# A change to a kernel

A Trainium2 kernel in raw Bass. Each change is traced through the code before it is run; then its result is given, and at the end why.

## The inputs

From the reference program:

~~~python
kernel_name = 'mk_decoder_postln_d1_seqx_r4_3c8a14'
~~~

The reference program's inputs, by name, type and shape:

~~~text
x: float32 [16, 128, 256]
ctx_1024: float32 [16, 128, 256]
L0_attn_wq: float32 [16, 256, 16]
L0_attn_bq: float32 [16, 1, 16]
L0_attn_wk: float32 [16, 256, 16]
L0_attn_bk: float32 [16, 1, 16]
L0_attn_wv: float32 [16, 256, 16]
L0_attn_bv: float32 [16, 1, 16]
L0_attn_wo: float32 [256, 256]
L0_attn_bo: float32 [256]
L0_xattn_w: float32 [256]
L0_xattn_u: float32 [256]
L0_ffn_Wg: float32 [8, 256]
L0_ffn_W1: float32 [8, 256, 1024]
L0_ffn_b1: float32 [8, 1024]
L0_ffn_W2: float32 [8, 1024, 256]
L0_ffn_b2: float32 [8, 256]
~~~

## The kernel

This version passes the check below. Parts that the changes do not touch are left out, as marked.

~~~python
import itertools
from contextlib import ExitStack
import concourse.bass as bass
from concourse import mybir
F32 = mybir.dt.float32
F32R = mybir.dt.float32r
F16 = mybir.dt.float16
BF16 = mybir.dt.bfloat16
ALU = mybir.AluOpType
ACT = mybir.ActivationFunctionType
AX_X = mybir.AxisListType.X
P = 128
EPS = 1e-5
def decoder_layer(nc, x, ctx_in, wq, wk, wv, wo, cols, bv, bo, wg, w1, b1, w2, b2, out):
    B, S, D = x.shape
    E, _, F = w1.shape
    H = 16
    DH = D // H
    C = D // P
    HC = H // C
    HQ = HC // 2
    FC = F // P
    G = FC // 2
    PAIR = 2
    NPAIR = B // PAIR
    TOK = PAIR * S
    BOTH = 2 * TOK
    VW = DH + 1
    QUADS = PAIR * C * 2
    UNITS = PAIR * C
    PW = C * F // G
    assert S == P and C == 2 and DH == 16 and BOTH == 512 and NPAIR * PAIR == B
    assert len(JOIN) == NPAIR and len(BEGIN) == NPAIR + 1
    VISITS = JOIN[-1] + E
    KEPT = range(E, JOIN[-2] + E)
    def active(n):
        return [p for p in range(NPAIR) if JOIN[p] <= n < JOIN[p] + E]
    def ring(n):
        return sorted(active(n), key=lambda p: p % 3)
    def units(n):
        return FC if len(active(n)) == 2 else G
    def items(n):
        m = units(n)
        order = [("U", u) for u in range(LAG)]
        for u in range(LAG, m):
            order += [("D", u - LAG), ("U", u)]
        return order + [("D", u) for u in range(m - LAG, m)]
    def splits(n, k):
        table = SPLIT_TWO if len(active(n)) == 2 else SPLIT_ONE
        return [(n + d, i, q) for d, i, q in table.get(k, []) if n + d < VISITS and n + d not in KEPT]
    def loads(n, k):
        table = LOAD_TWO if len(active(n)) == 2 else LOAD_ONE
        return [(n + d, i, q) for d, i, q in table.get(k, []) if n + d in KEPT]
    FIRST_UNIT = list(itertools.accumulate((units(n) for n in range(VISITS)), initial=0))
    FIRST_ITEM = list(itertools.accumulate((len(items(n)) for n in range(VISITS)), initial=0))
    EVACUATED = list(itertools.accumulate((PAIR * len(active(n)) for n in range(VISITS)), initial=0))
    def last_reader(n, q):
        return FIRST_UNIT[n] + (q + 1) * (units(n) // G) - 1
    def steps(item):
        return [(p, s) for p in range(1, NPAIR + 1) for s in range(STEPS if p < NPAIR else GATE_STEP[-1] + 1)
                if BEGIN[p] + s * LENGTH[p] // STEPS == item]
    with ExitStack() as ctx:
        def sb(name, shape, dt=F32):
            return ctx.enter_context(nc.sbuf_tensor(name, shape, dt))
        def sem(name):
            return ctx.enter_context(nc.semaphore(name))
        ident = sb("ident", [P, P])
        head_mask = sb("head_mask", [P, HC])
        ramp = sb("ramp", [P, S])
        ones = sb("ones", [P, S])
        proj_hi = sb("proj_hi", [P, 4, C, D], F32R)
        proj_lo = sb("proj_lo", [P, 4, C, D], F32R)
# ... lines 73 to 94 left out
        q_hi = sb("q_hi", [P, C, PAIR * S], F32R)
        q_lo = sb("q_lo", [P, C, PAIR * S], F32R)
        k_both = sb("k_both", [P, 2, C, PAIR * S])
        k_hi = sb("k_hi", [P, C, PAIR * S], F32R)
        kd = sb("kd", [P, 2, PAIR, HC, S], F32R)
        v_all = sb("v_all", [P, PAIR, D])
        v_cat = sb("v_cat", [P, PAIR, H, 3 * VW], BF16)
        v_hi, v_mid, v_lo = (v_cat[:, :, :, i * VW:(i + 1) * VW] for i in range(3))
        pv_sum = sb("pv_sum", [P, 2, HC, VW])
        neg_max = sb("neg_max", [P, QUADS, HQ])
        probs = sb("probs", [P, 2, 2, HQ, S])
# ... lines 106 to 138 left out
        h_hi = sb("h_hi", [P, HALF, BOTH], F32R)
        h_lo = sb("h_lo", [P, HALF, BOTH], F32R)
        acc = sb("acc", [P, 2, PAIR, D])
        projections = w_raw[:, RAW - 4:RAW].rearrange("p i (c d) -> p i c d", c=C)
        w1h = w1_hi[:].rearrange("p (c f) -> p c f", c=C)
        w1l = w1_lo[:].rearrange("p (c f) -> p c f", c=C)
        w2h = w2_hi[:].rearrange("p (c d) -> p c d", c=FC)
        w2l = w2_lo[:].rearrange("p (c d) -> p c d", c=FC)
        scan_a, scan_b = inc_a, inc_b
        mix = exp_k[:]
        up_ps = [ctx.enter_context(nc.psum_tensor(f"up_ps{i}", [P, BOTH], F32)) for i in range(2)]
        down_ps = [ctx.enter_context(nc.psum_tensor(f"down_ps{i}", [P, 512], F32)) for i in range(2)]
        bank = [ctx.enter_context(nc.psum_tensor(f"bank{i}", [P, 512], F32)) for i in range(4)]
        def piece(w, i, q):
            if i == 0:
                return w[:].rearrange("p (c f) -> p c f", c=C)[:, :, q * F // G:(q + 1) * F // G]
            return w[:].rearrange("p (c d) -> p c d", c=FC)[:, q * FC // G:(q + 1) * FC // G, :]
        w_parts = nc.dram_tensor("w_parts", [E, 2, 2, G, P, PW], F32, kind="Internal").ap()
        def by_piece(t, i):
            return t.rearrange("p (c f) -> p c f", c=C if i == 0 else FC // G)
        def raw(m, i):
            return w_raw[:, m % RAW].rearrange("p (c f) -> p c f", c=C if i == 0 else FC // G)
        def turn_of(n):
            return n if n < E else n - len(KEPT)
        def sequence(n, i, q):
            return 2 * G * turn_of(n) + ORDER.index((i, q))
        def by_chunk(t):
            return t[:].rearrange("p (c n) -> p c n", c=C)
        def by_head(t):
            return t[:].rearrange("p (h t) -> p h t", h=HQ)
        def by_tile(t):
            return t[:].rearrange("p (j d) -> p j d", j=PAIR)
        def by_cjt(t):
            return t[:].rearrange("p (c j t) -> p c j t", c=C, j=PAIR)
        consts_loaded = sem("consts_loaded")
        masks_made = sem("masks_made")
        proj_loaded = [sem(f"proj_loaded{i}") for i in range(2)]
        proj_hi_ready = sem("proj_hi_ready")
        proj_ready = sem("proj_ready")
        decay_ready = sem("decay_ready")
        dve_setup = sem("dve_setup")
        act_setup = sem("act_setup")
        x_loaded = sem("x_loaded")
        ctx_loaded = sem("ctx_loaded")
        xt_ps = sem("xt_ps")
# ... lines 184 to 190 left out
        k_hi_ready = sem("k_hi_ready")
        k_rest_ready = sem("k_rest_ready")
        kd_ready = sem("kd_ready")
        first_keys_ready = sem("first_keys_ready")
        v_step = sem("v_step")
        scores_ps = sem("scores_ps")
        max_ready = sem("max_ready")
        shifted = sem("shifted")
# ... lines 199 to 259 left out
        CONSTS = 10
        def first(p):
            return p == 0
        def route_bank(b, i):
            return down_ps[1] if first(b) else bank[2 + i]
        def score_banks(p, u):
            return (bank, up_ps, down_ps, up_ps)[u] if first(p) else bank
        def turned(p, u):
            return down_ps if first(p) and u % 2 else bank[2:4]
        first_keys = [t[:].rearrange("p g (a t) -> p (g a) t", t=S).rearrange("p (j h) t -> p j h t", j=PAIR)
                      for t in (h_hi, h_lo)]
        def keys(p, c, j, heads):
            if first(p) and c == 1:
                return [t[:, j, heads, :] for t in first_keys]
            return kd[:, 0, j, heads, :], kd[:, 1, j, heads, :]
        def values_by_head(t):
            return t[:].rearrange("p j (h e) -> p j h e", h=H)
        block = ctx.enter_context(nc.Block())
        @block.sync
        def _(sp):
            def load_x(p):
                sp.wait_ge(xt_ps, p)
                sp.wait_ge(x_bo_ready, p)
                sp.dma_start(x_in[:], x[PAIR * p:PAIR * (p + 1)].rearrange("j s d -> s j d")).then_inc(x_loaded, 16)
            def load_ctx(p):
                sp.wait_ge(ctx_t_ps, p)
                sp.dma_start(ctx_sb[:], ctx_in[PAIR * p:PAIR * (p + 1)].rearrange("j s d -> s j d")).then_inc(ctx_loaded, 16)
# ... lines 287 to 302 left out
            def keep(n, i, q):
                sp.wait_ge((w1_ready, w2_ready)[i], G * n + q + 1)
                for part, t in enumerate(((w1_hi, w1_lo), (w2_hi, w2_lo))[i]):
                    sp.dma_start(by_piece(w_parts[n, i, part, q], i), piece(t, i, q).bitcast(F32)).then_inc(kept[i][q], 16)
            def load_kept(n, i, q):
                sp.wait_ge(kept[i][q], 16 * 2 * E)
                sp.wait_ge((up_done, down_done)[i], last_reader(n - 1, q) + 1)
                for part, t in enumerate(((w1_hi, w1_lo), (w2_hi, w2_lo))[i]):
                    sp.dma_start(piece(t, i, q).bitcast(F32), by_piece(w_parts[n % E, i, part, q], i)).then_inc(kept_loaded[i][q], 16)
            def store(p):
                sp.wait_ge(out_ready, p + 1)
                sp.dma_start(out[PAIR * p:PAIR * (p + 1)].rearrange("j s d -> s j d"), acc[:, p % 2]).then_inc(stored, 16)
# ... lines 315 to 359 left out
        def _(pe):
            def product(ps, hi, lo, rhs_hi, rhs_lo, first=True, last=True):
                nc.tensor.matmul(ps, hi, rhs_hi, start=first, stop=False)
                nc.tensor.matmul(ps, hi, rhs_lo, start=False, stop=False)
                return nc.tensor.matmul(ps, lo, rhs_hi, start=False, stop=last)
            def project(ps, which, c):
                for kc in range(C):
                    cols = slice(c * P, (c + 1) * P)
                    mm = product(ps, proj_hi[:, which, kc, cols], proj_lo[:, which, kc, cols],
                                 xt_hi[:, kc, :], xt_lo[:, kc, :], kc == 0, kc == C - 1)
                return mm
            def project_rows(ps, which, j):
                for kc in range(C):
                    rows = slice(j * S, (j + 1) * S)
                    mm = product(ps, xt_hi[:, kc, rows], xt_lo[:, kc, rows],
                                 proj_hi[:, which, kc, :], proj_lo[:, which, kc, :], kc == 0, kc == C - 1)
                return mm
            def turn(dst, src):
                for c in range(C):
                    for j in range(PAIR):
                        mm = nc.tensor.transpose(dst[:, c, j * S:(j + 1) * S], src[:, j, c * P:(c + 1) * P], ident[:])
                return mm
            def scores(p, u):
                c, j = divmod(u, PAIR)
                if first(p) and u == 2:
                    pe.wait_ge(first_keys_ready, 1)
                rows = slice(j * S, (j + 1) * S)
                if u == 2 and not first(p):
                    pe.wait_ge(att_ready, UNITS * p + 2)
                for i in range(2):
                    if u == 0 or u == 2 and not first(p):
                        pe.wait_ge(kd_ready, i + 1 if first(p) else 2 * C * p + (2 * c + i - 1))
                    if u % 2 and not first(p):
                        pe.wait_ge(shifted, QUADS * p + (2 * u - 1 + i))
                    if u == 3 and first(p):
                        pe.wait_ge(shifted, 3 + i)
                    keys_hi, keys_lo = keys(p, c, j, slice(i * HQ, (i + 1) * HQ))
                    product(by_head(score_banks(p, u)[i]), q_hi[:, c, rows], q_lo[:, c, rows],
                            keys_hi, keys_lo).then_inc(scores_ps, 1)
            def turn_probs(p, u):
                if u == 0 and not first(p):
                    pe.wait_ge(x2_ready, p)
                if u == 1 and first(p):
                    pe.wait_ge(shifted, 6)
                for i in range(2):
                    g = 2 * u + i
                    pe.wait_ge(probs_ready, QUADS * p + (g + 1))
                    for h in range(HQ):
                        mm = nc.tensor.transpose(by_head(turned(p, u)[i])[:, h, :], probs[:, u % 2, i, h, :], ident[:])
                    mm.then_inc(pt_ps, 1)
            def weigh_values(p, u):
                c, j = divmod(u, PAIR)
                if u == 0:
                    pe.wait_ge(v_step, 5 * (p + 1))
                if u % 2 == 0 and not first(p):
                    pe.wait_ge(shifted, QUADS * p + (2 * u + 4))
                if first(p) and u < 2:
                    pe.wait_ge(shifted, 2)
                if first(p) and u >= 2:
                    pe.wait_ge(att_ready, u - 1)
                for i in range(2):
                    pe.wait_ge(pt_ready, QUADS * p + (2 * u + i + 1))
                    for h in range(HQ):
                        slot = i * HQ + h
# ... lines 424 to 427 left out
                        mm = nc.tensor.matmul(ps[:, 0:2 * VW], lo, v_cat[:, j, head, 0:2 * VW], start=False, stop=True,
                                              skip_group_check=True)
                    mm.then_inc(pv_ps, 1)
            def attend(p, s):
                if s == X_STEP:
                    pe.wait_ge(x_loaded, 16 * (p + 1))
                    turn(by_chunk(bank[0]), x_in).then_inc(xt_ps, 1)
                if s == QK_STEP:
                    if first(p):
                        pe.wait_ge(proj_ready, 2)
                    else:
                        pe.wait_ge(ctx_t_ready, p)
                    pe.wait_ge(xt_ready, p + 1)
                    project(by_chunk(bank[2])[:, 0, :], 1, 0)
                    project(by_chunk(bank[2])[:, 1, :], 1, 1).then_inc(k_ps, 1)
                    project(by_chunk(bank[1])[:, 0, :], 0, 0)
                    project(by_chunk(bank[1])[:, 1, :], 0, 1).then_inc(q_ps, 1)
                if s == V_STEP:
                    if first(p):
                        pe.wait_ge(proj_ready, 4)
                    elif p > 1:
                        pe.wait_ge(x2_biased, p)
                    project_rows(by_tile(bank[3])[:, 0, :], 2, 0)
                    project_rows(by_tile(bank[3])[:, 1, :], 2, 1).then_inc(v_ps, 1)
                if s == SCORE_STEP[0]:
                    pe.wait_ge(q_ready, p + 1)
                    if not first(p):
                        pe.wait_ge(exps_ready, p)
                for u in range(UNITS):
                    if s == SCORE_STEP[u]:
                        scores(p, u)
                    if s == TURN_STEP[u]:
                        turn_probs(p, u)
                    if s == VALUE_STEP[u]:
                        weigh_values(p, u)
                if s == ATT_STEP:
                    pe.wait_ge(att_ready, UNITS * (p + 1))
                    turn(by_chunk(bank[2]), att).then_inc(att_t_ps, 1)
                if s == WO_STEP:
                    pe.wait_ge(att_t_ready, p + 1)
                    project_rows(by_tile(bank[3])[:, 0, :], 3, 0)
                    project_rows(by_tile(bank[3])[:, 1, :], 3, 1).then_inc(wo_ps, 1)
                if s == CTX_STEP:
                    pe.wait_ge(ctx_loaded, 16 * (p + 1))
                    turn(by_chunk(bank[1]), ctx_sb).then_inc(ctx_t_ps, 1)
                if s == Y1_STEP:
                    pe.wait_ge(y1_ready, p + 1)
                    turn(by_chunk(bank[0]), y1).then_inc(y1t_ps, 1)
                if s == BACK_STEP:
                    pe.wait_ge(mix_ready, p + 1)
                    for j in range(PAIR):
                        for c in range(C):
                            mm = nc.tensor.transpose(by_tile(bank[2])[:, j, c * P:(c + 1) * P], mix[:, c, j, :], ident[:])
                    mm.then_inc(x2_ps, 1)
            def route(b, part):
                if part == 0:
# ... lines 484 to 501 left out
                if part == 4:
                    pe.wait_ge(gate_all_ready, b + 1)
                    for t in range(PAIR):
                        mm = nc.tensor.transpose(route_bank(b, 0)[0:3 * E, t * S:(t + 1) * S],
                                                 gate_all[:, t].rearrange("p k e -> p (k e)").bitcast(F32), ident[:])
                    mm.then_inc(gate_t_ps, 1)
                if part == 5:
                    pe.wait_ge(gate_t_ready, b + 1)
                    if first(b):
                        pe.wait_ge(dve_setup, DVE_SETUP)
                    for t in range(PAIR):
                        mm = nc.tensor.matmul(by_tile(route_bank(b, 1))[:, t, :], gate_t[:, t * S:(t + 1) * S], b2_all[:], start=True, stop=True)
                    mm.then_inc(b2_ps, 1)
            def tokens(t, kc, n):
                at = [p % 3 for p in ring(n)]
                if len(at) == 1:
                    return t[:, kc, at[0], :]
                return t[:, kc, at[0]:at[1] + 1:at[1] - at[0], :]
            def weights(n, i, q):
                if n in KEPT:
                    pe.wait_ge(kept_loaded[i][q], 16 * 2 * (n - E + 1))
                else:
                    pe.wait_ge((w1_ready, w2_ready)[i], G * turn_of(n) + q + 1)
            def up(n, u):
# ... lines 526 to 531 left out
                if unit >= 2:
                    pe.wait_ge(gelu_done, unit - 1)
                if units(n) == FC:
                    cols = slice(u * P, (u + 1) * P)
                    for kc in range(C):
                        mm = product(up_ps[unit % 2][:].rearrange("p (a t) -> p a t", a=2), w1h[:, kc, cols], w1l[:, kc, cols],
                                     tokens(x2t_hi, kc, n), tokens(x2t_lo, kc, n), kc == 0, kc == C - 1)
                else:
                    for k in range(2):
                        cols = slice((2 * u + k) * P, (2 * u + k + 1) * P)
                        for kc in range(C):
                            mm = product(up_ps[unit % 2][:, k * TOK:(k + 1) * TOK], w1h[:, kc, cols], w1l[:, kc, cols],
                                         tokens(x2t_hi, kc, n), tokens(x2t_lo, kc, n), kc == 0, kc == C - 1)
                mm.then_inc(up_done, 1)
            def down(n, u):
                unit = FIRST_UNIT[n] + u
                if u == 0 and n > 0:
                    pe.wait_ge(added, EVACUATED[n])
                weights(n, 1, u * G // units(n))
                pe.wait_ge(h_ready, unit + 1)
                pairs = len(active(n))
                for k in range(2 // pairs):
                    c = u if pairs == 2 else 2 * u + k
                    for a in range(pairs):
                        for j in range(PAIR):
# ... lines 557 to 561 left out
                            mm = nc.tensor.matmul(ps, lo, w2h[:, c, :], start=False, stop=c == FC - 1 and j == PAIR - 1,
                                                  skip_group_check=True)
                mm.then_inc(down_done, 1)
            pe.wait_ge(masks_made, MASKS)
            for s in FIRST_ORDER:
                attend(0, s)
# ... lines 568 to 586 left out
        def _(act):
            def attend(p, s):
                if s == X_STEP:
                    act.wait_ge(xt_ps, p + 1)
                    nc.scalar.activation(xt_hi[:], by_chunk(bank[0]), ACT.Copy).then_inc(xt_hi_ready, 1)
                if s == QK_STEP:
                    act.wait_ge(k_ps, p + 1)
                    for dst in (k_both[:, 0], k_hi):
                        for c in range(C):
                            a = nc.scalar.activation(dst[:, c, :], by_chunk(bank[2])[:, c, :], ACT.Identity,
                                                     bias=bqk[:, 1, c:c + 1])
                    a.then_inc(k_hi_ready, 1)
                    act.wait_ge(q_ps, p + 1)
                    for dst in (q_all, q_hi):
                        for c in range(C):
                            a = nc.scalar.activation(dst[:, c, :], by_chunk(bank[1])[:, c, :], ACT.Identity,
                                                     bias=bq_scaled[:, c:c + 1], scale=DH ** -0.5)
                    a.then_inc(q_hi_ready, 1)
                    if first(p):
                        act.wait_ge(masks_made, MASKS)
                        act.wait_ge(k_rest_ready, 1)
                        for h in range(HC):
                            for part, t in enumerate(first_keys):
                                a = nc.scalar.activation(t[:, :, h, :], k_both[:, part, 1, :].rearrange("p (j t) -> p j t", j=PAIR),
                                                         ACT.Copy, scale=head_mask[:, h:h + 1])
                        a.then_inc(first_keys_ready, 1)
                for u in range(UNITS):
                    if s == EXP_STEP[u]:
                        for i in range(2):
                            act.wait_ge(shifted, QUADS * p + (2 * u + i + 1))
                            nc.scalar.activation(probs[:, u % 2, i], probs[:, u % 2, i], ACT.Exp).then_inc(probs_ready, 1)
                    if s == TURN_STEP[u]:
                        for i in range(2):
                            g = 2 * u + i
                            act.wait_ge(pt_ps, QUADS * p + (g + 1))
                            if u > 1:
                                act.wait_ge(pv_ps, QUADS * p + (g - 3))
                            nc.scalar.activation(pt_hi[:, u % 2, i], by_head(turned(p, u)[i]), ACT.Copy).then_inc(pt_hi_ready, 1)
                if s == ATT_STEP:
                    act.wait_ge(att_t_ps, p + 1)
                    nc.scalar.activation(xt_hi[:], by_chunk(bank[2]), ACT.Copy).then_inc(att_hi_ready, 1)
                if s == CTX_STEP:
                    act.wait_ge(ctx_t_ps, p + 1)
                    nc.scalar.activation(ctx_t[:], by_cjt(bank[1]), ACT.Copy).then_inc(ctx_t_ready, 1)
                if s == XEXP_STEP:
                    act.wait_ge(y1t_ps, p + 1)
                    k = by_cjt(bank[0])
                    nc.scalar.activation(inc_b[:, :, :, 2:S], k[:, :, :, 1:S - 1], ACT.Exp, scale=-1.0).then_inc(exp_minus_ready, 1)
                    nc.scalar.activation(exp_k[:], k, ACT.Exp)
                    for c in range(C):
                        nc.scalar.activation(exp_uk[:, c], k[:, c], ACT.Exp, bias=wu[:, 1, c:c + 1])
                    a = nc.scalar.activation(y1t[:], k, ACT.Copy)
                    a.then_inc(exps_ready, 1)
            def route(b, part):
                if part == 0:
                    for c in range(C):
                        act.wait_ge(x2t_ps, C * b + (c + 1))
                        nc.scalar.activation(x2t_hi[:, c, b % 3, :], bank[c][:, 0:TOK], ACT.Copy).then_inc(x2t_hi_ready, 1)
                if part == 3:
                    act.wait_ge(route_step, 5 * b + 3)
                    nc.scalar.activation(route_exps[:], logits[:], ACT.Exp).then_inc(route_exp, 1)
                if part == 4:
                    act.wait_ge(gate_t_ps, b + 1)
                    nc.scalar.activation(gate_t[:], route_bank(b, 0)[0:3 * E, 0:TOK], ACT.Copy).then_inc(gate_t_ready, 1)
            def hidden_hi(n, u):
                unit = FIRST_UNIT[n] + u
                act.wait_ge(gelu_done, unit + 1)
                if unit >= HALF:
                    act.wait_ge(down_done, unit - HALF + 1)
                nc.scalar.activation(h_hi[:, unit % HALF, :], h_all[:, unit % HALL, :], ACT.Copy).then_inc(h_hi_ready, 1)
            def hidden(n, u):
                unit, e = FIRST_UNIT[n] + u, n % E
                act.wait_ge(up_done, unit + 1)
                if unit >= HALL:
                    act.wait_ge(h_ready, unit - HALL + 1)
                for k in range(FC // units(n)):
                    col, wide = e * FC + u * FC // units(n) + k, BOTH * units(n) // FC
                    a = nc.scalar.activation(h_all[:, unit % HALL, k * wide:(k + 1) * wide],
                                             up_ps[unit % 2][:, k * wide:(k + 1) * wide],
                                             ACT.Gelu_apprx_tanh, bias=b1_all[:, col:col + 1])
                a.then_inc(gelu_done, 1)
            def split_hi(n, i, q):
                m = sequence(n, i, q)
                act.wait_ge(raw_loaded[m % RAW], 16 * (m // RAW + 1))
                if i == 1 and n > 0:
                    act.wait_ge(down_done, last_reader(n - 1, q) + 1)
                if 0 < n < E:
                    act.wait_ge(kept[i][q], 16 * 2 * n)
                nc.scalar.activation(piece((w1_hi, w2_hi)[i], i, q), raw(m, i), ACT.Copy)\
                    .then_inc((w1_hi_ready, w2_hi_ready)[i], 1)
            def split_projection(i):
                nc.scalar.activation(proj_hi[:, i], projections[:, i], ACT.Copy).then_inc(proj_hi_ready, 1)
# ... lines 679 to 716 left out
        def _(dve):
            def low(dst, src, hi):
                return nc.vector.tensor_tensor(dst, src, hi.bitcast(F32), ALU.subtract)
            def moments_of(src, which, step, base):
                tiles = len(src)
                for j in range(tiles):
                    i = nc.vector.bn_stats(stats[:, j, :], src[j])
                i.then_inc(step, 1)
                dve.wait_ge(step, 2 * base + 1)
                nc.vector.tensor_copy(spare[:, which:which + 1], stats[:, 0, 1:2])
                for j in range(tiles):
                    i = nc.vector.bn_aggr(moments[:, which, j, :], stats[:, j, :])
                i.then_inc(step, 1)
            def norm(src, dst, which, rstd_done, base):
                dve.wait_ge(rstd_done, base + 1)
                for j in range(len(src)):
                    i = nc.vector.tensor_scalar(dst[j], src[j], moments[:, which, j, 0:1], rstd[:, which, j:j + 1],
                                                ALU.subtract, ALU.mult)
                return i
            def diagonal(p, c, part):
                if c == 0 and part == 0:
                    dve.wait_ge(k_rest_ready, p + 1)
                if c > 0 and part == 0:
                    dve.wait_ge(scores_ps, QUADS * p + 2 * PAIR * c)
                for h in (2 * part, 2 * part + 1):
                    i = nc.vector.tensor_scalar(kd[:, :, :, h, :], k_both[:, :, c, :].rearrange("p a (j t) -> p a j t", j=PAIR),
                                                head_mask[:, h:h + 1], None, ALU.mult)
                if h % HQ == HQ - 1:
                    i.then_inc(kd_ready, 1)
            def scan(i, state, inc):
                for c in range(C):
                    for j in range(PAIR):
                        o = nc.vector.tensor_tensor_scan(state[:, c, j, :], decay_row[:, i, c, :], inc[:, c, j, :],
                                                         0.0, ALU.mult, ALU.add)
                return o
            def attend(p, s):
# ... lines 753 to 755 left out
                if s == QK_STEP + 1:
                    dve.wait_ge(k_hi_ready, p + 1)
                    low(k_both[:, 1], k_both[:, 0], k_hi[:]).then_inc(k_rest_ready, 1)
                    dve.wait_ge(q_hi_ready, p + 1)
                    low(q_lo[:], q_all[:], q_hi[:]).then_inc(q_ready, 1)
                for c in range(C):
                    for part in range(HC // 2):
                        if s == DIAGONAL_STEP[c][part] and not (first(p) and c == 1):
                            diagonal(p, c, part)
                if s == V_STEP:
                    dve.wait_ge(v_ps, p + 1)
                    for j in range(PAIR):
                        i = nc.vector.tensor_tensor(v_all[:, j], by_tile(bank[3])[:, j], bv_all[:], ALU.add)
                    i.then_inc(v_step, 1)
                for u in range(UNITS):
                    c, j = divmod(u, PAIR)
                    if s == SCORE_STEP[u]:
                        for i in range(2):
                            g = 2 * u + i
                            dve.wait_ge(scores_ps, QUADS * p + (g + 1))
                            nc.vector.tensor_reduce(neg_max[:, g, :], by_head(score_banks(p, u)[i]), AX_X, ALU.max,
                                                    negate=True).then_inc(max_ready, 1)
                        for i in range(2):
                            g = 2 * u + i
                            dve.wait_ge(max_ready, QUADS * p + (g + 1))
                            if u >= 2:
                                dve.wait_ge(pt_ps, QUADS * p + (g - 3))
                            nc.vector.tensor_tensor(probs[:, u % 2, i], by_head(score_banks(p, u)[i]),
                                                    neg_max[:, g, :].rearrange("p (h a) -> p h a", a=1).to_broadcast([P, HQ, S]),
                                                    ALU.add).then_inc(shifted, 1)
                    if s == TURN_STEP[u]:
                        for i in range(2):
                            g = 2 * u + i
                            dve.wait_ge(pt_hi_ready, QUADS * p + (g + 1))
                            nc.vector.tensor_tensor(pt_lo[:, u % 2, i], by_head(turned(p, u)[i]), pt_hi[:, u % 2, i], ALU.subtract)\
                                .then_inc(pt_ready, 1)
                    if s == VALUE_STEP[u]:
                        dve.wait_ge(pv_ps, QUADS * p + (2 * u + 2))
                        parts = bank[u % 2][:, 0:HC * 3 * VW].rearrange("p (h k e) -> p h e k", h=HC, k=3)
                        rows = pv_sum[:, u % 2]
                        nc.vector.tensor_reduce(rows, parts, AX_X, ALU.add).then_inc(pv_summed, 1)
                        dve.wait_ge(pv_summed, UNITS * p + (u + 1))
                        nc.vector.reciprocal(inv_sum[:, u, :], rows[:, :, DH]).then_inc(inv_ready, 1)
                        dve.wait_ge(inv_ready, UNITS * p + (u + 1))
                        nc.vector.tensor_tensor(att[:, j, c * P:(c + 1) * P].rearrange("p (h e) -> p h e", h=HC), rows[:, :, 0:DH],
                                                inv_sum[:, u, :].rearrange("p (h a) -> p h a", a=1).to_broadcast([P, HC, DH]),
                                                ALU.mult).then_inc(att_ready, 1)
                if s == ATT_STEP:
                    dve.wait_ge(att_hi_ready, p + 1)
                    low(xt_lo[:], by_chunk(bank[2]), xt_hi[:]).then_inc(att_t_ready, 1)
                if s == WO_STEP:
                    dve.wait_ge(wo_ps, p + 1)
                    dve.wait_ge(x_bo_ready, p + 1)
                    nc.vector.tensor_tensor(y1[:], by_tile(bank[3]), x_bo[:], ALU.add).then_inc(y1_sum, 1)
                    dve.wait_ge(y1_sum, p + 1)
                    moments_of([y1[:, j] for j in range(PAIR)], 0, ln1_step, p)
# ... lines 812 to 843 left out
            def over_experts(v):
                return v[:].rearrange("p (t a) -> p t a", a=1).to_broadcast([P, PAIR, E])
# ... lines 846 to 875 left out
            def hidden_lo(n, u):
                unit = FIRST_UNIT[n] + u
                dve.wait_ge(h_hi_ready, unit + 1)
                low(h_lo[:, unit % HALF, :], h_all[:, unit % HALL, :], h_hi[:, unit % HALF, :]).then_inc(h_ready, 1)
            def add_expert(n):
                dve.wait_ge(down_done, FIRST_UNIT[n + 1])
                for a, p in enumerate(ring(n)):
                    if n == JOIN[p]:
                        dve.wait_ge(x2_biased, p + 1)
                        if p >= 2:
                            dve.wait_ge(stored, 16 * (p - 1))
                    for t in range(PAIR):
                        nc.vector.scalar_tensor_tensor(out=acc[:, p % 2, t, :], in0=by_tile(down_ps[a])[:, t, :],
                                                       scalar=gate[:, p % 3, t, n % E:n % E + 1],
                                                       in1=x2_all[:, p % 2, t, :] if n == JOIN[p] else acc[:, p % 2, t, :],
                                                       op0=ALU.mult, op1=ALU.add).then_inc(added, 1)
            def split_lo(n, i, q):
                m = sequence(n, i, q)
                dve.wait_ge((w1_hi_ready, w2_hi_ready)[i], G * turn_of(n) + q + 1)
                low(piece((w1_lo, w2_lo)[i], i, q), raw(m, i), piece((w1_hi, w2_hi)[i], i, q))\
                    .then_inc((w1_ready, w2_ready)[i], 1)
            def finish(p, part):
                tiles = [acc[:, p % 2, t] for t in range(PAIR)]
                if part == 0:
                    dve.wait_ge(added, EVACUATED[JOIN[p] + E])
                    moments_of(tiles, 2, ln3_step, p)
                else:
                    norm(tiles, tiles, 2, ln3_rstd, p).then_inc(out_ready, 1)
            def split_projection(i):
                dve.wait_ge(proj_hi_ready, i + 1)
                low(proj_lo[:, i], projections[:, i], proj_hi[:, i]).then_inc(proj_ready, 1)
# ... lines 907 to 912 left out
            dve.wait_ge(dve_setup, 1)
            nc.vector.tensor_tensor_scan(ramp[:], ones[:], ones[:], 0.0, ALU.mult, ALU.add).then_inc(dve_setup, 1)
            dve.wait_ge(dve_setup, 2)
            nc.vector.tensor_scalar(ramp[:], ramp[:], -2.0, 0.0, ALU.add, ALU.max)
            attend(0, X_STEP)
            for i in range(4):
                split_projection(i)
            dve.wait_ge(masks_made, MASKS)
            for s in FIRST_ORDER[1:]:
                attend(0, s)
                if s == ATT_STEP:
                    dve.wait_ge(act_setup, 3)
                    dve.wait_ge(masks_made, MASKS + 2)
                    low(wg_both[:, :, 1, :], wg_raw[:], wg_both[:, :, 0, :])
                    nc.vector.tensor_scalar(b2_raw[:], b2_raw[:], third[:, 0:1], None, ALU.mult)
                    nc.vector.tensor_scalar(third[:, 1:2], third[:, 0:1], -2.0, 1.0, ALU.mult, ALU.add).then_inc(dve_setup, 1)
                    dve.wait_ge(dve_setup, DVE_SETUP - 2)
                    nc.vector.scalar_tensor_tensor(out=b2_all[:], in0=b2_hi[:].bitcast(F32), scalar=third[:, 1:2], in1=b2_raw[:],
                                                   op0=ALU.mult, op1=ALU.add).then_inc(dve_setup, 1)
                if s == ATT_STEP:
                    dve.wait_ge(decay_ready, 1)
# ... lines 934 to 969 left out
        def _(pool):
            def root(which, tiles, step, eps_done, rstd_done, base):
                pool.wait_ge(step, 2 * base + 2)
                nc.gpsimd.tensor_tensor(var_eps[:, which, 0:tiles], moments[:, which, 0:tiles, 1], eps_row[:, 0:tiles],
                                        ALU.add).then_inc(eps_done, 1)
                pool.wait_ge(eps_done, base + 1)
                nc.gpsimd.tensor_tensor(rstd[:, which, 0:tiles], var_eps[:, which, 0:tiles], power[:, 0:tiles],
                                        ALU.pow).then_inc(rstd_done, 1)
            def attend(p, s):
                if s == X_STEP:
                    pool.wait_ge(x_loaded, 16 * (p + 1))
                    if not first(p):
                        pool.wait_ge(y1_sum, p)
                    for j in range(PAIR):
                        i = nc.gpsimd.tensor_tensor(x_bo[:, j], x_in[:, j], bo_all[:], ALU.add)
                    i.then_inc(x_bo_ready, 1)
                if s == WO_STEP:
                    root(0, PAIR, ln1_step, ln1_eps, ln1_rstd, p)
                if s == VSPLIT_STEP:
                    pool.wait_ge(v_step, 5 * p + 1)
                    nc.gpsimd.tensor_copy(v_hi[:, :, :, 0:DH], values_by_head(v_all)).then_inc(v_step, 1)
                    pool.wait_ge(v_step, 5 * p + 2)
                    nc.gpsimd.tensor_tensor(values_by_head(v_all), values_by_head(v_all), v_hi[:, :, :, 0:DH], ALU.subtract).then_inc(v_step, 1)
                    pool.wait_ge(v_step, 5 * p + 3)
                    nc.gpsimd.tensor_copy(v_mid[:, :, :, 0:DH], values_by_head(v_all)).then_inc(v_step, 1)
                    pool.wait_ge(v_step, 5 * p + 4)
                    nc.gpsimd.tensor_tensor(v_lo[:, :, :, 0:DH], values_by_head(v_all), v_mid[:, :, :, 0:DH], ALU.subtract).then_inc(v_step, 1)
                if s == BACK_STEP:
                    root(1, PAIR, ln2_step, ln2_eps, ln2_rstd, p)
            def split_lo(n, i, q):
                m = sequence(n, i, q)
                pool.wait_ge((w1_hi_ready, w2_hi_ready)[i], G * n + q + 1)
                nc.gpsimd.tensor_tensor(piece((w1_lo, w2_lo)[i], i, q), raw(m, i), piece((w1_hi, w2_hi)[i], i, q).bitcast(F32),
                                        ALU.subtract).then_inc((w1_ready, w2_ready)[i], 1)
            def finish(b):
                root(2, PAIR, ln3_step, ln3_eps, ln3_rstd, b)
# ... lines 1006 to 1015 left out
            nc.gpsimd.affine_select(out=head_mask[:], in_=head_mask[:], compare_op=ALU.is_ge, fill=0.0,
                                    base=DH - 1, pattern=[[DH, HC]], channel_multiplier=-1).then_inc(masks_made, 1)
            nc.gpsimd.memset(third[:], 1.0).then_inc(masks_made, 1)
            pool.wait_ge(masks_made, 7)
            nc.gpsimd.affine_select(out=third[:], in_=third[:], compare_op=ALU.is_ge, fill=0.0,
                                    base=-2 * E, pattern=[[0, 2]], channel_multiplier=1).then_inc(masks_made, 1)
            pool.wait_ge(consts_loaded, 16 * CONSTS)
            attend(0, X_STEP)
# ... lines 1024 to 1037 left out
X_STEP, QK_STEP, V_STEP, VSPLIT_STEP = 1, 3, 5, 13
SCORE_STEP = [8, 10, 24, 26]
EXP_STEP = [12, 13, 28, 29]
TURN_STEP = [14, 17, 30, 32]
VALUE_STEP = [16, 19, 31, 34]
ATT_STEP, CTX_STEP, WO_STEP, NORM1_STEP, Y1_STEP = 36, 37, 38, 40, 42
XEXP_STEP, BACK_STEP, NORM2_STEP = 44, 54, 56
DIAGONAL_STEP = [[4, 4, 5, 5], [19, 20, 21, 22]]
REC_STEP = [48, 50, 51, 52]
ROUTE_STEP = [58, 60, 61, 62]
GATE_STEP = [0, 3]
STEPS = 64
JOIN = (0, 5, 8, 13, 16, 21, 24, 29)
BEGIN = (None, 0, 40, 88, 152, 216, 280, 344, 408)
LENGTH = (None, 40, 48, 64, 64, 64, 64, 64, 64)
LAG = 3
HALL, HALF, RAW = 3, 4, 12
NORM3_ITEM, STORE_ITEM = 2, 4
ORDER = [(0, 0), (0, 1), (1, 0), (0, 2), (1, 1), (0, 3), (1, 2), (1, 3)]
SPLIT_TWO = {1: [(0, 1, 3)], 3: [(1, 0, 0)], 6: [(1, 0, 1)], 8: [(1, 1, 0)], 10: [(1, 0, 2)], 12: [(1, 1, 1)],
             14: [(1, 0, 3)], 15: [(1, 1, 2)]}
LOAD_TWO = {0: [(0, 1, 3)], 2: [(1, 0, 0)], 5: [(1, 0, 1), (1, 1, 0)], 9: [(1, 0, 2), (1, 1, 1)], 13: [(1, 0, 3), (1, 1, 2)]}
LOAD_ONE = {0: [(0, 1, 3)], 1: [(1, 0, 0)], 2: [(1, 0, 1)], 3: [(1, 0, 2), (1, 1, 0)], 5: [(1, 0, 3), (1, 1, 1)], 6: [(1, 1, 2)]}
SPLIT_ONE = {1: [(0, 1, 3)], 2: [(1, 0, 0)], 3: [(1, 0, 1)], 4: [(1, 1, 0)], 5: [(1, 0, 2)], 6: [(1, 1, 1), (1, 0, 3)],
             7: [(1, 1, 2)]}
FIRST_ORDER = ([X_STEP, QK_STEP, QK_STEP + 1, V_STEP, SCORE_STEP[0], SCORE_STEP[1], SCORE_STEP[2],
# ... lines 1064 to 1066 left out
FIRST_ROUTE = {1: [1], 2: [2], 3: [3], 5: [4], 6: [5]}
FIRST_SPLIT = {EXP_STEP[1]: [(0, 0), (0, 1)], TURN_STEP[1]: [(0, 2), (0, 3)], EXP_STEP[3]: [(1, 0), (1, 1), (1, 2)]}
MASKS = 6
DVE_SETUP = 5
def kernel(**inputs):
# ... lines 1072 to 1075 left out
    D = a["x"].shape[2]
    E, F = a["ffn_b1"].shape
# ... lines 1078 to 1090 left out
    for name, v in laid.items():
        arrays[f"in_{name}_dram"] = _np.ascontiguousarray(v)
        args.append(nc.dram_tensor(f"in_{name}_dram", v.shape, mybir.dt.from_np(v.dtype), kind="ExternalInput").ap())
    out = nc.dram_tensor("out_dram", a["x"].shape, F32, kind="ExternalOutput").ap()
# ... lines 1095 to 1097 left out
~~~

## The check

Each version is built for the chip and then run in the instruction-level simulator with its race detector on. The run must end, and the outputs must be finite and agree with the reference within bounds. A version can fail by a data race, a semaphore race, a deadlock, NaN or inf, wrong values, a read of memory that it has not written, or a refusal by the build. The simulator fills memory that was never written with NaN and refuses most reads of bytes that still belong to an earlier tile. The race detector takes semaphore waits and drains, with what follows from them, as order. Queue order serves between TensorE's matmuls and transposes, except in the row-tile case below; on another engine it does not order a compute instruction's write after an earlier compute instruction's read, whatever the distance. It also counts as data races, when nothing orders them, two engines on one PSUM bank and 32-partition quadrant, reads included; two matmuls from different row tiles of one tiling mode into one bank and quadrant; and two Pool instructions in which different Q7 cores both read or both write the same 16 partitions, the cores being counted from each operand's start partition. A wait on an engine's compute instruction covers its earlier compute instructions. Most reads of SBUF or PSUM bytes last written under another tensor's name are refused, padding included.

## Change 1, to the kernel above

~~~diff
--- before.py
+++ after.py
@@ -26,6 +26,7 @@
     TOK = PAIR * S
     BOTH = 2 * TOK
     VW = DH + 1
+    TWO = 2 * DH
     QUADS = PAIR * C * 2
     UNITS = PAIR * C
     PW = C * F // G
@@ -66,6 +67,7 @@
             return ctx.enter_context(nc.semaphore(name))
         ident = sb("ident", [P, P])
         head_mask = sb("head_mask", [P, HC])
+        parity = sb("parity", [P, 2])
         ramp = sb("ramp", [P, S])
         ones = sb("ones", [P, S])
         proj_hi = sb("proj_hi", [P, 4, C, D], F32R)
@@ -96,7 +98,7 @@
         q_lo = sb("q_lo", [P, C, PAIR * S], F32R)
         k_both = sb("k_both", [P, 2, C, PAIR * S])
         k_hi = sb("k_hi", [P, C, PAIR * S], F32R)
-        kd = sb("kd", [P, 2, PAIR, HC, S], F32R)
+        kd = sb("kd", [P, 2, C, 2, PAIR * S], F32R)
         v_all = sb("v_all", [P, PAIR, D])
         v_cat = sb("v_cat", [P, PAIR, H, 3 * VW], BF16)
         v_hi, v_mid, v_lo = (v_cat[:, :, :, i * VW:(i + 1) * VW] for i in range(3))
@@ -146,9 +148,12 @@
         w2l = w2_lo[:].rearrange("p (c d) -> p c d", c=FC)
         scan_a, scan_b = inc_a, inc_b
         mix = exp_k[:]
-        up_ps = [ctx.enter_context(nc.psum_tensor(f"up_ps{i}", [P, BOTH], F32)) for i in range(2)]
-        down_ps = [ctx.enter_context(nc.psum_tensor(f"down_ps{i}", [P, 512], F32)) for i in range(2)]
-        bank = [ctx.enter_context(nc.psum_tensor(f"bank{i}", [P, 512], F32)) for i in range(4)]
+        up_two = ctx.enter_context(nc.psum_tensor("up_ps", [P, 2, BOTH], F32))
+        down_two = ctx.enter_context(nc.psum_tensor("down_ps", [P, 2, 512], F32))
+        bank_two = [ctx.enter_context(nc.psum_tensor(f"bank{i}", [P, 2, 512], F32)) for i in range(2)]
+        up_ps = [up_two[:, i] for i in range(2)]
+        down_ps = [down_two[:, i] for i in range(2)]
+        bank = [bank_two[i // 2][:, i % 2] for i in range(4)]
         def piece(w, i, q):
             if i == 0:
                 return w[:].rearrange("p (c f) -> p c f", c=C)[:, :, q * F // G:(q + 1) * F // G]
@@ -163,13 +168,13 @@
         def sequence(n, i, q):
             return 2 * G * turn_of(n) + ORDER.index((i, q))
         def by_chunk(t):
-            return t[:].rearrange("p (c n) -> p c n", c=C)
+            return t.rearrange("p (c n) -> p c n", c=C)
         def by_head(t):
-            return t[:].rearrange("p (h t) -> p h t", h=HQ)
+            return t.rearrange("p (h t) -> p h t", h=HQ)
         def by_tile(t):
-            return t[:].rearrange("p (j d) -> p j d", j=PAIR)
+            return t.rearrange("p (j d) -> p j d", j=PAIR)
         def by_cjt(t):
-            return t[:].rearrange("p (c j t) -> p c j t", c=C, j=PAIR)
+            return t.rearrange("p (c j t) -> p c j t", c=C, j=PAIR)
         consts_loaded = sem("consts_loaded")
         masks_made = sem("masks_made")
         proj_loaded = [sem(f"proj_loaded{i}") for i in range(2)]
@@ -177,6 +182,7 @@
         proj_ready = sem("proj_ready")
         decay_ready = sem("decay_ready")
         dve_setup = sem("dve_setup")
+        parity_ready = sem("parity_ready")
         act_setup = sem("act_setup")
         x_loaded = sem("x_loaded")
         ctx_loaded = sem("ctx_loaded")
@@ -191,7 +197,6 @@
         k_hi_ready = sem("k_hi_ready")
         k_rest_ready = sem("k_rest_ready")
         kd_ready = sem("kd_ready")
-        first_keys_ready = sem("first_keys_ready")
         v_step = sem("v_step")
         scores_ps = sem("scores_ps")
         max_ready = sem("max_ready")
@@ -263,15 +268,11 @@
         def route_bank(b, i):
             return down_ps[1] if first(b) else bank[2 + i]
         def score_banks(p, u):
-            return (bank, up_ps, down_ps, up_ps)[u] if first(p) else bank
+            return (up_two, down_two) if first(p) and u == 1 else bank_two
+        def by_tile_head(t):
+            return t[:, :, 0:2 * S].rearrange("p b (a t) -> p b a t", a=2)
         def turned(p, u):
-            return down_ps if first(p) and u % 2 else bank[2:4]
-        first_keys = [t[:].rearrange("p g (a t) -> p (g a) t", t=S).rearrange("p (j h) t -> p j h t", j=PAIR)
-                      for t in (h_hi, h_lo)]
-        def keys(p, c, j, heads):
-            if first(p) and c == 1:
-                return [t[:, j, heads, :] for t in first_keys]
-            return kd[:, 0, j, heads, :], kd[:, 1, j, heads, :]
+            return (up_ps, down_ps, bank[2:4], up_ps)[u] if first(p) else bank[2:4]
         def values_by_head(t):
             return t[:].rearrange("p j (h e) -> p j h e", h=H)
         block = ctx.enter_context(nc.Block())
@@ -381,26 +382,27 @@
                 return mm
             def scores(p, u):
                 c, j = divmod(u, PAIR)
-                if first(p) and u == 2:
-                    pe.wait_ge(first_keys_ready, 1)
                 rows = slice(j * S, (j + 1) * S)
+                if j == 0:
+                    pe.wait_ge(kd_ready, C * p + c + 1)
                 if u == 2 and not first(p):
                     pe.wait_ge(att_ready, UNITS * p + 2)
-                for i in range(2):
-                    if u == 0 or u == 2 and not first(p):
-                        pe.wait_ge(kd_ready, i + 1 if first(p) else 2 * C * p + (2 * c + i - 1))
-                    if u % 2 and not first(p):
-                        pe.wait_ge(shifted, QUADS * p + (2 * u - 1 + i))
-                    if u == 3 and first(p):
-                        pe.wait_ge(shifted, 3 + i)
-                    keys_hi, keys_lo = keys(p, c, j, slice(i * HQ, (i + 1) * HQ))
-                    product(by_head(score_banks(p, u)[i]), q_hi[:, c, rows], q_lo[:, c, rows],
-                            keys_hi, keys_lo).then_inc(scores_ps, 1)
+                if u % 2 and not first(p):
+                    pe.wait_ge(shifted, QUADS * p + 2 * u)
+                if u >= 2 and first(p):
+                    pe.wait_ge(shifted, (0, 0, 2, 6)[u])
+                for last, (q, k) in enumerate(((q_hi, 0), (q_hi, 1), (q_lo, 0))):
+                    for r in range(HC // 2):
+                        at = slice(r * TWO, (r + 1) * TWO)
+                        mm = nc.tensor.matmul(by_tile_head(score_banks(p, u)[r // 2])[:, r % 2], q[at, c, rows],
+                                              kd[at, k, c, :, rows], start=last == 0, stop=last == 2)
+                        if last == 2 and r % 2:
+                            mm.then_inc(scores_ps, 1)
             def turn_probs(p, u):
                 if u == 0 and not first(p):
                     pe.wait_ge(x2_ready, p)
-                if u == 1 and first(p):
-                    pe.wait_ge(shifted, 6)
+                if u % 2 == 0:
+                    pe.wait_ge(shifted, QUADS * p + 2 * u + 4)
                 for i in range(2):
                     g = 2 * u + i
                     pe.wait_ge(probs_ready, QUADS * p + (g + 1))
@@ -414,7 +416,7 @@
                 if u % 2 == 0 and not first(p):
                     pe.wait_ge(shifted, QUADS * p + (2 * u + 4))
                 if first(p) and u < 2:
-                    pe.wait_ge(shifted, 2)
+                    pe.wait_ge(shifted, QUADS)
                 if first(p) and u >= 2:
                     pe.wait_ge(att_ready, u - 1)
                 for i in range(2):
@@ -451,6 +453,7 @@
                     project_rows(by_tile(bank[3])[:, 1, :], 2, 1).then_inc(v_ps, 1)
                 if s == SCORE_STEP[0]:
                     pe.wait_ge(q_ready, p + 1)
+                    pe.wait_ge(v_step, 5 * p + 1)
                     if not first(p):
                         pe.wait_ge(exps_ready, p)
                 for u in range(UNITS):
@@ -534,7 +537,7 @@
                 if units(n) == FC:
                     cols = slice(u * P, (u + 1) * P)
                     for kc in range(C):
-                        mm = product(up_ps[unit % 2][:].rearrange("p (a t) -> p a t", a=2), w1h[:, kc, cols], w1l[:, kc, cols],
+                        mm = product(up_ps[unit % 2].rearrange("p (a t) -> p a t", a=2), w1h[:, kc, cols], w1l[:, kc, cols],
                                      tokens(x2t_hi, kc, n), tokens(x2t_lo, kc, n), kc == 0, kc == C - 1)
                 else:
                     for k in range(2):
@@ -602,14 +605,6 @@
                             a = nc.scalar.activation(dst[:, c, :], by_chunk(bank[1])[:, c, :], ACT.Identity,
                                                      bias=bq_scaled[:, c:c + 1], scale=DH ** -0.5)
                     a.then_inc(q_hi_ready, 1)
-                    if first(p):
-                        act.wait_ge(masks_made, MASKS)
-                        act.wait_ge(k_rest_ready, 1)
-                        for h in range(HC):
-                            for part, t in enumerate(first_keys):
-                                a = nc.scalar.activation(t[:, :, h, :], k_both[:, part, 1, :].rearrange("p (j t) -> p j t", j=PAIR),
-                                                         ACT.Copy, scale=head_mask[:, h:h + 1])
-                        a.then_inc(first_keys_ready, 1)
                 for u in range(UNITS):
                     if s == EXP_STEP[u]:
                         for i in range(2):
@@ -733,16 +728,12 @@
                     i = nc.vector.tensor_scalar(dst[j], src[j], moments[:, which, j, 0:1], rstd[:, which, j:j + 1],
                                                 ALU.subtract, ALU.mult)
                 return i
-            def diagonal(p, c, part):
-                if c == 0 and part == 0:
+            def diagonal(p, c):
+                if c == 0:
                     dve.wait_ge(k_rest_ready, p + 1)
-                if c > 0 and part == 0:
-                    dve.wait_ge(scores_ps, QUADS * p + 2 * PAIR * c)
-                for h in (2 * part, 2 * part + 1):
-                    i = nc.vector.tensor_scalar(kd[:, :, :, h, :], k_both[:, :, c, :].rearrange("p a (j t) -> p a j t", j=PAIR),
-                                                head_mask[:, h:h + 1], None, ALU.mult)
-                if h % HQ == HQ - 1:
-                    i.then_inc(kd_ready, 1)
+                for a in range(2):
+                    i = nc.vector.tensor_scalar(kd[:, :, c, a, :], k_both[:, :, c, :], parity[:, a:a + 1], None, ALU.mult)
+                i.then_inc(kd_ready, 1)
             def scan(i, state, inc):
                 for c in range(C):
                     for j in range(PAIR):
@@ -759,9 +750,8 @@
                     dve.wait_ge(q_hi_ready, p + 1)
                     low(q_lo[:], q_all[:], q_hi[:]).then_inc(q_ready, 1)
                 for c in range(C):
-                    for part in range(HC // 2):
-                        if s == DIAGONAL_STEP[c][part] and not (first(p) and c == 1):
-                            diagonal(p, c, part)
+                    if s == DIAGONAL_STEP[c]:
+                        diagonal(p, c)
                 if s == V_STEP:
                     dve.wait_ge(v_ps, p + 1)
                     for j in range(PAIR):
@@ -773,15 +763,16 @@
                         for i in range(2):
                             g = 2 * u + i
                             dve.wait_ge(scores_ps, QUADS * p + (g + 1))
-                            nc.vector.tensor_reduce(neg_max[:, g, :], by_head(score_banks(p, u)[i]), AX_X, ALU.max,
-                                                    negate=True).then_inc(max_ready, 1)
+                            nc.vector.tensor_reduce(neg_max[:, g, :].rearrange("p (b a) -> p b a", b=2),
+                                                    by_tile_head(score_banks(p, u)[i]), AX_X, ALU.max, negate=True).then_inc(max_ready, 1)
                         for i in range(2):
                             g = 2 * u + i
                             dve.wait_ge(max_ready, QUADS * p + (g + 1))
                             if u >= 2:
                                 dve.wait_ge(pt_ps, QUADS * p + (g - 3))
-                            nc.vector.tensor_tensor(probs[:, u % 2, i], by_head(score_banks(p, u)[i]),
-                                                    neg_max[:, g, :].rearrange("p (h a) -> p h a", a=1).to_broadcast([P, HQ, S]),
+                            nc.vector.tensor_tensor(probs[:, u % 2, i].rearrange("p (b a) t -> p b a t", b=2),
+                                                    by_tile_head(score_banks(p, u)[i]),
+                                                    neg_max[:, g, :].rearrange("p (b a o) -> p b a o", b=2, o=1).to_broadcast([P, 2, 2, S]),
                                                     ALU.add).then_inc(shifted, 1)
                     if s == TURN_STEP[u]:
                         for i in range(2):
@@ -918,6 +909,8 @@
             for i in range(4):
                 split_projection(i)
             dve.wait_ge(masks_made, MASKS)
+            nc.vector.tensor_reduce(parity[:], head_mask[:].rearrange("p (g a) -> p a g", a=2), AX_X, ALU.add).then_inc(parity_ready, 1)
+            dve.wait_ge(parity_ready, 1)
             for s in FIRST_ORDER[1:]:
                 attend(0, s)
                 if s == ATT_STEP:
@@ -1042,7 +1035,7 @@
 VALUE_STEP = [16, 19, 31, 34]
 ATT_STEP, CTX_STEP, WO_STEP, NORM1_STEP, Y1_STEP = 36, 37, 38, 40, 42
 XEXP_STEP, BACK_STEP, NORM2_STEP = 44, 54, 56
-DIAGONAL_STEP = [[4, 4, 5, 5], [19, 20, 21, 22]]
+DIAGONAL_STEP = [4, 5]
 REC_STEP = [48, 50, 51, 52]
 ROUTE_STEP = [58, 60, 61, 62]
 GATE_STEP = [0, 3]
~~~

### Trace

1. Hunks in order.
- `TWO = 32`; new SBUF `parity` [P,2].
- `kd` becomes [P, 2, C, 2, PAIR*S].
- PSUM becomes four [P,2,512] tensors, with `up_ps`, `down_ps` and `bank` as slices; the `by_*` helpers drop `[:]`.
- `parity_ready` added, `first_keys_ready` removed.
- `score_banks` returns two double-bank tensors; `by_tile_head` added; `turned` changed; `first_keys` and `keys` removed.
- PE: `scores` uses 32-row slices; waits change in `turn_probs` and `weigh_values`; `v_step` wait added at `SCORE_STEP[0]`; `[:]` dropped in `up`.
- ACT: the first-key block is removed.
- DVE: `diagonal(p, c)`, the reduce and shift shapes, and the parity reduce. `DIAGONAL_STEP = [4, 5]`.

2. Geometry of `scores`. HC=8, so r runs 0..3 and `at` is 0:32, 32:64, 64:96, 96:128. The output `by_tile_head(score_banks(p, u)[r // 2])[:, r % 2]` is [128,2,128], 256 columns at the start of one bank. For `bank_two`, r=0..3 go to banks 0..3. For p=0, u=1 they go to up 0, up 1, down 0, down 1. The moving operand `kd[at, k, c, :, rows]` is [32,2,128], and the stationary one is [32,128]. Start partitions 0/32/64/96 are legal row tiles by the Trainium skill's TensorE page.

3. Do two row tiles meet in one bank? Within a call each r has its own bank, and its three passes (`start=last == 0`, then two accumulates) stay in that row tile. Between calls bank r always gets row tile r. One other small-K matmul is `b2_ps`, on `gate_t` of 3E rows from partition 0, into bank 3 or `down_ps[1]`. For p>1, V waits `x2_biased` p and scores then wait `v_step` 5p+1. For b=0, the wait on `shifted` separates the earlier `down_ps[1]` scores from it. Semaphores order these pairs.

4. Head order. Partition 16h..16h+15 belongs to head h. `parity[p,a]` sums `head_mask[p, 2g+a]`, so it is 1 where h%2==a. Row tile r holds heads 2r and 2r+1, and h = 4i+2b+a with i=r//2, b=r%2. `neg_max` splits its four entries as (b a) and `probs` does the same. Products are q_hi·k0, q_hi·k1, q_lo·k0, as before. Values match.

5. `parity`: the DVE reduce follows `dve.wait_ge(masks_made, MASKS)`. The `third` memset is the seventh increment, so the sixth completes `head_mask`. `dve.wait_ge(parity_ready, 1)` precedes every diagonal. Written before read.

6. `kd`: each c increments `kd_ready` once; p=0 gives 1, 2, and p=7 gives 15, 16. PE waits `C * p + c + 1` at j==0: 15 and 16 for p=7. Before diagonal(p) overwrites, DVE has waited on every `scores_ps` of p-1, so the reads are done. `k_both` overwriting on ACT waits `k_ps`, which PE raises after its `kd_ready` waits. Steps 4 and 5 are `QK_STEP + 1` and `V_STEP`, both in the printed prefix of `FIRST_ORDER`. The c=1 diagonal comes before V on DVE, and its operands need nothing from PE beyond k.

7. Increments. `scores_ps` rises at r=1 and r=3 of the last pass, two per unit as before. MATMULs complete in program order, so r=1 covers r=0. DVE then reads banks 0 and 1 while PE may write banks 2 and 3: different banks.

8. p≥1, banks 2 and 3 at u=0. K in bank 2 was read by ACT before `q_hi_ready`, hence before `q_ready` p+1. V in bank 3 was read by DVE, closed by the new `v_step` 5p+1. u=1 waits `shifted` 8p+2, all of u=0. Turn 0 (step 14) waits 8p+4. Turn 1 (17) follows value 0, which waited `pt_ready` 8p+2. u=2 (24) waits `att_ready` 4p+2 for banks 0/1, and value 1 waited `pt_ready` 8p+4 for banks 2/3. u=3 waits 8p+6, turn 2 waits 8p+8, and turn 3 follows value 2's `pt_ready` 8p+6. For p=7 these read 58, 60, 30, 62, 64. All four banks are guarded.

9. p≥1: does the `x2_ready` wait in turn 0 now come too late for bank 2? The `QK_STEP` projection at step 3 already writes bank 2, so u=0 at step 8 is not its first writer. The gate transpose in bank 2 is read by ACT ahead of its k copy on that strict FIFO, and `gate_t_ready` is waited in `route`, part 5. `route` is partly left out; no new hazard follows from the printed lines.

10. p=0 banks. u=0 writes 0..3 after `q_ready` 1 and `v_step` 1. u=1 takes the untouched up/down banks. u=2 waits `shifted` 2, u=3 waits 6. Turn 0 writes `up_ps` and turn 1 `down_ps` after `shifted` 4. Turn 2 writes banks 2/3 after 8. Turn 3 reuses `up_ps` after `pt_ready` 2, waited in value 0. Values 0 and 1 write banks 0/1 after 8. `up` later reuses `up_ps` behind value 3's `pt_ready` 8.

11. Can p=0 lock up? DVE's shift for u=2 waits `pt_ps` 1 and 2, from turn 0. Scores 3 now wait `shifted` 6, where they used to wait 3 and 4. So PE must issue turn 0 before scores 3. Likewise values 0 wait `shifted` 8; the u=3 shifts need `pt_ps` 4, so turn 1 and scores 3 must both precede values 0. The prefix ends at `SCORE_STEP[2],` and the deciding lines 1064 to 1066 are left out. With scores 3 directly after scores 2 this would be a cycle; with turn 0 between them, and both scores 3 and turn 1 ahead of values 0, it runs. The new `turned` table (`up_ps` for turn 0, because scores 2 sit in banks 2/3) fits scores 2, turn 0, scores 3, turn 1, values 0. Nothing printed establishes a cycle.

12. Does turn 0's `shifted` 4 lock? Scores 1 precede it in the prefix, and u<2 shifts have no `pt_ps` wait. Closed.

13. Legality. Each double tensor is 4 KiB, and four of them fill 16 KiB of PSUM. The shift has free dims 2,2,128 with one PSUM input. The reduce maps [2,2,128] to [2,2]. Each matmul writes within one bank. `kd` halves from 16 to 8 KiB and `parity` adds little. Printed callers of `by_chunk`, `by_tile`, `by_head` and `by_cjt` pass slices, on which `rearrange` works; callers in left-out parts cannot be checked.

14. Removed ACT block. It held the `masks_made` and `k_rest_ready` waits, which served only its own reads. Its h_hi/h_lo writes go too, and those buffers are next written by `hidden_hi` and `hidden_lo` before `down` reads them. The `scores_ps` wait dropped from `diagonal` protected a shared kd slot for c=1; `kd` now has a slot per c.

15. Weighing: no data race, value fault or illegal operand follows. The riskiest new access is row tile 3's write to bank 3 at u=0, closed by `pe.wait_ge(v_step, 5 * p + 1)`. The remaining doubt is the left-out middle of `FIRST_ORDER` against `shifted` 6 and 8, which would show as a deadlock. A pass is the likelier forecast.

Verdict before the run: it passes the check (chance of passing: 74 in 100).

### Result

The version passed the check. It also gave the right result on a Trainium2 chip.

## Why change 1 passed

A near version deadlocked:

~~~text
DeadlockException: Deadlock detected!
simulate(): machine quiescent with 28 timeline(s) still parked — deadlock:
  core 0 I-11840: parked on SemWait { wait: SyncWait { sync_type: semaphore, id: 124, ant_name: Some("scores_ps"), wait_mode: sem_ge_imm, wait_value: Some(5), wait_reg: None }, receive_overhead_ns: 7 }
  core 0 I-1352: parked on SemWait { wait: SyncWait { sync_type: semaphore, id: 122, ant_name: Some("kd_ready"), wait_mode: sem_ge_imm, wait_value: Some(2), wait_reg: None }, receive_overhead_ns: 12 }
[cut]
~~~

From that version to this one:

~~~diff
--- before.py
+++ after.py
@@ -1036,5 +1036,5 @@
 ATT_STEP, CTX_STEP, WO_STEP, NORM1_STEP, Y1_STEP = 36, 37, 38, 40, 42
 XEXP_STEP, BACK_STEP, NORM2_STEP = 44, 54, 56
-DIAGONAL_STEP = [4, 6]
+DIAGONAL_STEP = [4, 5]
 REC_STEP = [48, 50, 51, 52]
 ROUTE_STEP = [58, 60, 61, 62]
~~~

For pair 0, DVE makes only the steps that `FIRST_ORDER` lists, so each of its diagonals needs a step that is listed there. The printed prefix runs `QK_STEP + 1, V_STEP, SCORE_STEP[0], SCORE_STEP[1], SCORE_STEP[2]`, that is 4, 5, 8, 10, 24. With `DIAGONAL_STEP = [4, 5]` both match. `diagonal(0, 0)` and `diagonal(0, 1)` raise `kd_ready` to 2, which `pe.wait_ge(kd_ready, C * p + c + 1)` asks for at u=2. Before this change pair 0 skipped the c=1 diagonal and took those keys from ACT, so the old table's steps 19 to 22 did not matter for it.

The near version had `[4, 6]`. No step 6 stands between 5 and 8 in the printed order, so `kd_ready` stops at 1. The message fits: one timeline is parked on `kd_ready` with wait value 2, likely PE at pair 0's u=2. Another is parked on `scores_ps` with 5, likely DVE's first reduce of u=2. Units 0 and 1 give only 4 increments. The deciding rule comes from the code: a `>=` wait needs its increment to be issued, and the step tables decide that.

The bank rules hold as well: each row tile r keeps its own bank within a call, and `pe.wait_ge(v_step, 5 * p + 1)` closes bank 3 before u=0.

The trace in hindsight. The forecast was right. Step 6 decided it: it counts `kd_ready` as 1, 2 for pair 0 and places steps 4 and 5 in the printed prefix, which is exactly what the near version lacked. Its 15 and 16 for p=7 recount correctly, as do the 58, 60, 30, 62, 64 of step 8. Step 11 rested on the left-out middle of `FIRST_ORDER`; the pass settles that turn 0 precedes scores 3, and that scores 3 and turn 1 precede values 0. Steps 9 and 13 left `route` and unprinted helper callers open; the build and the simulator pass settle the callers, and the simulator reported no race. Step 15 ranked bank 3 as the riskiest access, not the step table, though step 6 had closed the latter.

To carry over. When work moves to another step of a table and the first pass runs its own list of steps, check that every new step number is in that list, and count the semaphore up to the value that the consumer waits for.
